# A change to a kernel

A Trainium2 kernel in raw Bass. Each change is traced through the code before it is run; then its result is given, and at the end why.

## The inputs

From the reference program:

~~~python
kernel_name = 'mk_gnn_resnorm_d2_gnn_r32_08b7fe'
_drawn_inputs = setup_inputs
def setup_inputs(seed: int=0):
    np.random.seed(seed)
    _w = jnp.asarray
    def _rec_inputs():
        import jax
        import jax.numpy as jnp
        _gk = jax.random.key(seed)
        x = -0.0002117 + 1 * jax.random.normal(jax.random.fold_in(_gk, 1), (3125, 256), jnp.float32)
        src = jax.random.randint(jax.random.fold_in(_gk, 2), (50000,), 0, 3125, jnp.int32)
        dst = jnp.minimum((3125 * jax.random.uniform(jax.random.fold_in(_gk, 3), (50000,)) ** 2.0).astype(jnp.int32), 99999)
        _o = jnp.argsort(dst, stable=True)
        src = src[_o]
        dst = dst[_o]
        edge_weight = jax.random.uniform(jax.random.fold_in(_gk, 12), (50000,), jnp.float32, 0.0, 1)
        return (x, src, dst, edge_weight)
    x, src, dst, edge_weight = _rec_inputs()
    def _L0_gnn_setup():
        import jax, jax.numpy as jnp
        import numpy as np
        N_NODES = 3125
        N_EDGES = 50000
        IN_FEATS = 256
        OUT_FEATS = 256
        key = jax.random.key(seed)
        k_h, k_norm, k_w, k_b, k_src, k_dst = jax.random.split(key, 6)
        stdv = 1.0 / np.sqrt(OUT_FEATS)
        return {'h': jax.random.normal(k_h, (N_NODES, IN_FEATS), dtype=jnp.float32), 'sym_norm': jax.random.uniform(k_norm, (N_EDGES,), dtype=jnp.float32), 'W': jax.random.uniform(k_w, (IN_FEATS, OUT_FEATS), dtype=jnp.float32, minval=-stdv, maxval=stdv), 'b': jax.random.uniform(k_b, (OUT_FEATS,), dtype=jnp.float32, minval=-stdv, maxval=stdv), 'src': jax.random.randint(k_src, (N_EDGES,), 0, N_NODES, dtype=jnp.int32), 'dst': jax.random.randint(k_dst, (N_EDGES,), 0, N_NODES, dtype=jnp.int32)}
    _L0_gnn_all = _L0_gnn_setup()
    _L0_gnn_in = {k: v for k, v in _L0_gnn_all.items() if k in ('W', 'b')}
    del _L0_gnn_all
    def _L1_gnn_setup():
        import jax, jax.numpy as jnp
        import numpy as np
        N_NODES = 50000
        N_EDGES = 25000
        HIDDEN = 256
        K_HOP = 3
        key = jax.random.key(seed)
        k1, k2, k3, k4 = jax.random.split(key, 4)
        x = jax.random.normal(k1, (N_NODES, HIDDEN), dtype=jnp.float32)
        W = jax.random.normal(k2, (K_HOP, HIDDEN, HIDDEN), dtype=jnp.float32) / jnp.sqrt(HIDDEN).astype(jnp.float32)
        b = jnp.zeros((K_HOP, HIDDEN), dtype=jnp.float32)
        src = jax.random.randint(k3, (N_EDGES,), 0, N_NODES, dtype=jnp.int32)
        dst = jax.random.randint(k4, (N_EDGES,), 0, N_NODES, dtype=jnp.int32)
        return {'x': x, 'W': W, 'b': b, 'src': src, 'dst': dst}
    _L1_gnn_all = _L1_gnn_setup()
    _L1_gnn_in = {k: v for k, v in _L1_gnn_all.items() if k in ('W', 'b')}
    del _L1_gnn_all
    return {'x': x, 'src': src, 'dst': dst, 'edge_weight': edge_weight, 'L0_gnn_W': _L0_gnn_in['W'], 'L0_gnn_b': _L0_gnn_in['b'], 'L1_gnn_W': _L1_gnn_in['W'], 'L1_gnn_b': _L1_gnn_in['b']}
def setup_inputs(seed=0):
    import zlib
    import numpy as np
    out = dict(_drawn_inputs(seed))
    spreads = {'L1_gnn_b': (0.0, 0.1)}
    factors = {'L0_gnn_b': 2.893}
    for name, (base, spread) in spreads.items():
        noise = np.random.default_rng([zlib.crc32(name.encode()), seed]).standard_normal(out[name].shape)
        drawn = base * np.exp(spread * noise) if base else spread * noise
        out[name] = jnp.asarray(drawn.astype(out[name].dtype))
    for name, factor in factors.items():
        out[name] = (out[name] * factor).astype(out[name].dtype)
    return out
~~~

## The kernel

This version passes the check below. Parts that the changes do not touch are left out, as marked.

~~~python
import concourse.bass as bass
from concourse import mybir
from contextlib import ExitStack
F32 = mybir.dt.float32
F16 = mybir.dt.float16
BF16 = mybir.dt.bfloat16
I32 = mybir.dt.int32
ALU = mybir.AluOpType
ACT = mybir.ActivationFunctionType
AX = mybir.AxisListType
P = 128
N, D, E = 3125, 256, 50000
HOPS = 3
NT = -(-N // P)
NLAST = N - (NT - 1) * P
NPAD = NT * P
HALVES = D // P
PARTS = 3
BC = 2
UB = 4
UC = UB * BC
NU = -(-E // (P * UC))
CH = NU * UC
NB = NU * UB
W = 64
WA = 32
ND = 1536
GC = 512
GD = ND // GC
# ... lines 30 to 35 stand in the diff
EXACT = 256.0
EPS = 1e-5
def gnn_program(nc, x, src_c, dst_c, wt_c, dst_r, w0, b0, w1, b1, out):
    ctx = ExitStack()
    with ctx:
        def sb(name, shape, dt):
            return ctx.enter_context(nc.sbuf_tensor(name, shape, dt))
        def ps(name, shape):
            return ctx.enter_context(nc.psum_tensor(name, shape, F32))
        def sem(name):
            return ctx.enter_context(nc.semaphore(name))
        stat_d = nc.dram_tensor("stat_d", (2, NB), F32).ap()
        x1_d = nc.dram_tensor("x1_d", (NPAD, D), F32).ap()
# ... lines 49 to 55 stand in the diff
        key = sb("key", [P, CH], F32)
        tmp = sb("tmp", [P, CH], F32)
# ... lines 58 to 71 stand in the diff
        bi1 = sb("bi1", [P, NB], I32)
        uidx = sb("uidx", [P, NB], F32)
        scf = sb("scf", [P, 4], F32)
        scal = sb("scal", [P, 4], I32)
        thr = sb("thr", [P, 2], F32)
        iotm = sb("iotm", [P, MN], F16)
        iotr = sb("iotr", [P, P], BF16)
        iotw = sb("iotw", [P, W], F32)
        zeros = sb("zeros", [P, GC], BF16)
        ones = sb("ones", [P, P], F32)
        zcol = sb("zcol", [P, 1], F32)
# ... lines 83 to 89 stand in the diff
        acc = sb("acc", [P, HALVES, ACCW], F32)
        rows = sb("rows", [P, UC, PARTS * D], BF16)
        rows_f = rows[:, :, :].bitcast(F32)
# ... lines 93 to 116 stand in the diff
        rs = sb("rs", [P, 4], F32)
        psA = [ps(f"psA{i}", [P, 2 * GC]) for i in range(2)]
# ... lines 119 to 128 stand in the diff
        s_iota = sem("s_iota")
        s_const = sem("s_const")
        s_hist = sem("s_hist")
        s_srow = sem("s_srow")
        s_sd = sem("s_sd")
        s_st = sem("s_st")
        s_scal = sem("s_scal")
        s_dve = sem("s_dve")
        s_tick = sem("s_tick")
        s_viol = sem("s_viol")
        s_vsum = sem("s_vsum")
# ... lines 140 to 146 stand in the diff
                "staged": sem(f"{name}_staged"),
                "hot": sem(f"{name}_hot"),
                "done": sem(f"{name}_done"),
                "added": sem(f"{name}_added"),
                "round": sem(f"{name}_round"),
                "dense": sem(f"{name}_dense"),
                "aggr": sem(f"{name}_aggr"),
                "lin": sem(f"{name}_lin"),
                "xin": [sem(f"{name}_xin{k}") for k in range(4)],
                "free": sem(f"{name}_free"),
                "var": sem(f"{name}_var"),
                "std": sem(f"{name}_std"),
                "nrm": sem(f"{name}_nrm"),
                "vhi": sem(f"{name}_vhi"),
                "rem": sem(f"{name}_rem"),
                "mid": sem(f"{name}_mid"),
                "low": sem(f"{name}_low"),
                "out": [sem(f"{name}_out{k}") for k in range(4)],
                "hpd": sem(f"{name}_hpd"),
# ... lines 166 to 172 stand in the diff
            return eng.value_load(scal[0:1, 1:2], min_val=1, max_val=NU)
        def first_unit_of(eng):
            return eng.value_load(scal[0:1, 2:3], min_val=0, max_val=NU - 1)
        def hop_units_of(eng):
            return eng.value_load(scal[0:1, 3:4], min_val=1, max_val=NU)
        def first_block_loops(eng, unit, ahead=None, after_build=None, after=None):
            eng.wait_ge(s_scal, 1)
            rounds = rounds_of(eng)
            nbu = build_units_of(eng)
            with eng.Fori(0, rounds) as j:
                if ahead:
                    ahead(j)
                with eng.Fori(0, nbu) as u:
                    unit(u, j * NU + u, j * nbu + u, j, nbu)
                if after_build:
                    after_build(j * nbu + nbu, j, nbu)
                with eng.If(nbu < NU):
                    with eng.Fori(nbu, NU) as u:
                        unit(u, j * NU + u, None, j, nbu)
                if after:
                    after(j * NU + NU, j)
        def hop_loops(eng, unit, ahead=None, after=None):
            rounds = rounds_of(eng)
            first = first_unit_of(eng)
            units = hop_units_of(eng)
            with eng.Fori(0, rounds) as j:
                if ahead:
                    ahead(j)
                with eng.Fori(0, units) as i:
                    u = nc.s_assert_within(first + i, 0, NU - 1, skip_runtime_bounds_check_because="first + units = NU")
# ... lines 203 to 211 stand in the diff
            sp.dma_start(drow_i[:, :], dst_r).then_inc(s_inr, 16)
            sp.dma_start(src[:, :], src_c).then_inc(s_in, 16)
            sp.dma_start(dst_i[:, :], dst_c).then_inc(s_in, 16)
            sp.dma_start(wt[:, :], wt_c).then_inc(s_in, 16)
            sp.wait_ge(s_srow, 1)
            sp.dma_start(stat_d.rearrange("k (p j) -> p k j", j=BC), srow[:, :, :]).then_inc(s_sd, 16)
# ... lines 218 to 223 left out
            for f in range(HOPS + 1):
                s = S[f]
                last = f == HOPS
                source = x if f == 0 else x1_d
                def load(t):
                    k, n = t % 4, tile_rows(t)
                    if t >= 4:
                        sp.wait_ge(s["free"], t - 3)
                    if t == NT - 1 and f == 0:
                        sp.wait_ge(s_const, 2)
                    sp.dma_start(xin[0:n, k, :], source[t * P:t * P + n, :]).then_inc(s["xin"][k], 16)
# ... lines 235 to 249 stand in the diff
                if f == 0 or last:
                    for k in range(4):
                        sp.wait_ge(s["out"][k], 16 * len(range(k, NT, 4)))
                if not last:
                    sp.wait_ge(s["hpd"], 16 * NT)
        @block.gpsimd
        def _(pool):
# ... lines 257 to 273 left out
            def first_unit(u, q, qb, j, nbu):
                for b in range(UB):
                    gather_block(S[0], q, b, x, lambda k: rows_f[:, k, 0:D])
            first_block_loops(pool, first_unit)
            for f in range(1, HOPS + 1):
# ... lines 279 to 282 left out
                pool.wait_ge(s_scal, 2)
                def hop_unit(u, q, j):
                    for b in range(UB):
                        gather_block(s, q, b, hp_d, lambda k: rows[:, k, :])
                hop_loops(pool, hop_unit)
        @block.scalar
        def _(act):
# ... lines 290 to 304 stand in the diff
                last = f == HOPS
# ... lines 306 to 311 stand in the diff
                        nc.scalar.activation(sd[:, t % 4:t % 4 + 1], mv[:, t % 4, 1:2], ACT.Sqrt,
                                             bias=epsc[:, 0:1]).then_inc(s["std"], 1)
                    a = t - 1
                    if not last and 0 <= a < NT:
                        act.wait_ge(s["nrm"], a + 1)
                        if a >= 4:
                            act.wait_ge(s["low"], a - 3)
# ... lines 319 to 328 left out
        def _(dve):
# ... lines 330 to 334 left out
            ops = {"ts": nc.vector.tensor_scalar, "tt": nc.vector.tensor_tensor,
                   "stt": nc.vector.scalar_tensor_tensor, "cp": nc.vector.tensor_copy,
                   "red": nc.vector.tensor_reduce, "set": nc.vector.memset,
                   "rec": nc.vector.reciprocal}
            def v(name, *args, **kw):
                link(ops[name](*args, **kw))
# ... lines 341 to 362 stand in the diff
            v("cp", srcq[:, :], itmp[:, :])
            v("ts", tmp[:, :], dst[:, :], float(NPAD), 64.0, ALU.is_ge, ALU.mult)
            v("tt", srcq_h[:, :], srcq[:, :], tmp[:, :], ALU.add)
# ... lines 366 to 386 stand in the diff
            def per_block(tab):
                return tab[:, :].rearrange("p (b c) -> p b c", c=BC)
            def run_chain(chained, done, steps):
                for i, make in enumerate(steps):
                    make().then_inc(chained, 1)
# ... lines 392 to 484 stand in the diff
            v("ts", thr[:, 0:1], thr[:, 1:2], float(ND), None, ALU.mult)
            v("ts", bt0[:, :], uidx[:, :], float(1 - NU), None, ALU.add)
            v("stt", bt1[:, :], stat[:, 1, :], thr[:, 0:1], bt0[:, :], ALU.is_ge, ALU.mult)
# ... lines 488 to 492 left out
            def tail(f):
                s = S[f]
                last = f == HOPS
                normed = f == 0 or last
                for step in range(NT + 3):
                    t = step
                    if t < NT:
                        k = t % 4
                        dve.wait_ge(s["lin"], t + 1)
                        if t >= 4 and not last:
# ... lines 503 to 510 stand in the diff
                            vec.scalar_tensor_tensor(xp[:, k, :], psW[t % 2][:, 0:D], 0.0, xin[:, k, :],
                                                     ALU.max, ALU.add).then_inc(s["free"], 1)
# ... lines 513 to 532 left out
                    if not last and 0 <= t < NT:
                        k = t % 4
                        dve.wait_ge(s["vhi"], t + 1)
                        vec.tensor_tensor(vv[:, k, :], vv[:, k, :], hp[:, t, 0, :],
                                          ALU.subtract).then_inc(s["rem"], 1)
                    t = step - 3
                    if not last and 0 <= t < NT:
                        k = t % 4
                        dve.wait_ge(s["mid"], t + 1)
                        vec.tensor_tensor(hp[:, t, 2, :], vv[:, k, :], hp[:, t, 1, :],
# ... lines 543 to 571 stand in the diff
                total = hop_loops(dve, hop_unit,
                                  ahead=lambda j: run_chain(s["round"], j * PERH, select), after=hop_close)
                dve.wait_ge(s["added"], total)
                for g in range(GD):
                    dve.wait_ge(s["dense"], g + 1)
                    for h in range(HALVES):
                        dense = psD(g, h)
# ... lines 579 to 591 stand in the diff
                for b in range(UB):
# ... lines 593 to 619 stand in the diff
                    if t >= 2:
                        pe.wait_ge(s["free"] if f in (0, HOPS) else s["nrm"], t - 1)
                    for h in range(HALVES):
                        lhs = acc[:, h, t * P:(t + 1) * P]
# ... lines 624 to 639 stand in the diff
                def hop_unit(q):
                    for b in range(UB):
                        slots = range(b * BC, (b + 1) * BC)
# ... lines 643 to 676 stand in the diff
    import numpy as np
    import concourse.bacc as bacc
# ... lines 679 to 702 left out
~~~

## The check

Each version is built for the chip and then run in the instruction-level simulator with its race detector on. The run must end, and the outputs must be finite and agree with the reference within bounds. A version can fail by a data race, a semaphore race, a deadlock, NaN or inf, wrong values, a read of memory that it has not written, or a refusal by the build. The simulator fills memory that was never written with NaN and refuses most reads of bytes that still belong to an earlier tile.

## Change 1, to the kernel above

~~~diff
--- before.py
+++ after.py
@@ -30,6 +30,7 @@
 AW = ND + WA
 ACCW = NPAD + W
 MN = NT * WA
+LAG = 2
 QSTEP = 5
 STEPS = NT // QSTEP
 PAD_DST = 8000
@@ -49,7 +50,6 @@
         hp_d = nc.dram_tensor("hp_d", (N, PARTS * D), BF16).ap()
         src = sb("src", [P, CH], I32)
         dst_i = sb("dst_i", [P, CH], I32)
-        wt = sb("wt", [P, CH], F32)
         dst = sb("dst", [P, CH], F32)
         dloc = sb("dloc", [P, CH], F32)
         dsel = sb("dsel", [P, CH], F32)
@@ -58,14 +58,12 @@
         srcq = sb("srcq", [P, CH], F32)
         srcq_h = sb("srcq_h", [P, CH], BF16)
         srcr_h = sb("srcr_h", [P, CH], BF16)
-        dstq_h = sb("dstq_h", [P, CH], BF16)
-        dstr_h = sb("dstr_h", [P, CH], BF16)
         srow = sb("srow", [NB // BC, 2, BC], F32)
         stat = sb("stat", [P, 2, NB], F32)
         gbase = sb("gbase", [P, NB], F32)
-        abase = sb("abase", [P, NB], F32)
+        wstep = sb("wstep", [P, NB], F32)
         gtab = sb("gtab", [P, BC + NB], I32)
-        atab = sb("atab", [P, BC + NB], I32)
+        atab = sb("atab", [P, UB + NB], I32)
         bt0 = sb("bt0", [P, NB], F32)
         bt1 = sb("bt1", [P, NB], F32)
         bi0 = sb("bi0", [P, NB], I32)
@@ -83,7 +81,9 @@
         epsc = sb("epsc", [P, 1], F32)
         W0 = sb("W0", [P, HALVES, D], F32)
         W1 = sb("W1", [P, HOPS, HALVES, D], F32)
+        ones_h = sb("ones_h", [P, P], BF16)
         b0s = sb("b0s", [1, D], F32)
+        b0p = sb("b0p", [1, PARTS, D], BF16)
         b1s = sb("b1s", [P, HOPS, D], F32)
         A = sb("A", [P, NT, AW], BF16)
         hp = sb("hp", [P, NT, PARTS, D], BF16)
@@ -93,24 +93,31 @@
         stage = sb("stage", [P, UC], I32)
         hot_1 = sb("hot_1", [P, UC, W], BF16)
         hp_flat = hp[:, :, :, :].rearrange("p q k d -> p (q k d)")
-        at_r = UC * MN
-        at_q = at_r + 2 * UC * P
-        at_w = at_q + 2 * UC * NT
-        hot_m = hp_flat[:, 0:at_r].rearrange("p (k m) -> p k m", k=UC)
-        hot_r = hp_flat[:, at_r:at_q].rearrange("p (h k m) -> p h k m", h=2, k=UC)
-        hot_q = hp_flat[:, at_q:at_w].rearrange("p (h k m) -> p h k m", h=2, k=UC)
-        hot_w = hp_flat[:, at_w:at_w + 2 * UC * W].bitcast(F32).rearrange("p (k m) -> p k m", k=UC)
-        at_t = at_w + 2 * UC * W
-        itmp = hp_flat[:, at_t:at_t + 2 * CH].bitcast(I32)
-        at_d = at_t + 2 * CH
+        at = [0]
+        def in_hp(shape, dt):
+            size = 1
+            for n in shape[1:]:
+                size *= n
+            size *= 2 if dt in (F32, I32) else 1
+            view = hp_flat[0:shape[0], at[0]:at[0] + size]
+            at[0] += size
+            return view if dt is BF16 else view.bitcast(dt)
+        hot_m = in_hp([P, UC, MN], BF16).rearrange("p (k m) -> p k m", k=UC)
+        hot_r = in_hp([P, UC, P], BF16).rearrange("p (k m) -> p k m", k=UC)
+        hot_q = in_hp([P, UC, NT], BF16).rearrange("p (k m) -> p k m", k=UC)
+        hot_w = in_hp([P, UC, W], F32).rearrange("p (k m) -> p k m", k=UC)
+        share_a = in_hp([P, UB, MN], BF16).rearrange("p (b m) -> p b m", b=UB)
+        itmp = in_hp([P, CH], I32)
+        wt = in_hp([P, CH], F32)
+        b0t = in_hp([1, D], F32)
         RD = BC * BC * P
-        drow_i = hp_flat[0:NB // BC, at_d:at_d + 2 * RD].bitcast(I32)
-        drow = hp_flat[0:NB // BC, at_d + 2 * RD:at_d + 4 * RD].bitcast(F32)
+        drow_i = in_hp([NB // BC, RD], I32)
+        drow = in_hp([NB // BC, RD], F32)
         norm = sb("norm", [P, 2, NT], F32)
+        ring = sb("ring", [P, ACCW], F32)
+        indeg = ring[0:1, :]
         viol = sb("viol", [P, 1], F32)
-        xin = sb("xin", [P, 4, D], F32)
-        xp = sb("xp", [P, 4, D], F32)
-        vv = sb("vv", [P, 4, D], F32)
+        xin, xp, vv = (ring[:, i * 4 * D:(i + 1) * 4 * D].rearrange("p (k d) -> p k d", k=4) for i in range(3))
         bst = sb("bst", [P, 4, 6], F32)
         mv = sb("mv", [P, 4, 2], F32)
         sd = sb("sd", [P, 4], F32)
@@ -119,10 +126,15 @@
         psG = ps("psG", [P, GC])
         psH = ps("psH", [P, GC])
         psW = [ps(f"psW{i}", [P, GC]) for i in range(2)]
-        hist = psH[:, 0:2 * NT].rearrange("p (k q) -> p k q", k=2)
-        def shares(f):
-            return [bank[:, 0:HALVES * W].rearrange("p (h d) -> p h d", h=HALVES)
-                    for bank in (psG, psH if f else psW[1])]
+        hist = psH[:, 0:NT]
+        def share_bank(f, i):
+            return psG if i == 0 else (psH if f else psW[1])
+        def share(f, b):
+            at = (b % 2) * HALVES * W
+            return share_bank(f, b // 2)[:, at:at + HALVES * W].rearrange("p (h d) -> p h d", h=HALVES)
+        def share_deg(f, b):
+            at = 2 * HALVES * W + (b % 2) * W
+            return share_bank(f, b // 2)[0:1, at:at + W]
         s_in = sem("s_in")
         s_inr = sem("s_inr")
         s_wts = sem("s_wts")
@@ -140,7 +152,13 @@
         s_deg = sem("s_deg")
         s_norm = sem("s_norm")
         s_bld = sem("s_bld")
+        s_evac = sem("s_evac")
         s_adda = sem("s_adda")
+        s_csum = sem("s_csum")
+        s_ind = sem("s_ind")
+        s_degs = sem("s_degs")
+        s_degr = sem("s_degr")
+        s_b0 = sem("s_b0")
         def phase_sems(name):
             return {
                 "landed": [sem(f"{name}_landed{k}") for k in range(UC)],
@@ -166,7 +184,7 @@
             }
         S = [phase_sems(f"f{k}") for k in range(HOPS + 1)]
         def tile_rows(t):
-            return P if t < NT - 1 else NLAST
+            return NLAST if t == NT - 1 else P
         def rounds_of(eng):
             return eng.value_load(scal[0:1, 0:1], min_val=1, max_val=NPAD // WA + 1)
         def build_units_of(eng):
@@ -203,9 +221,13 @@
                     unit(u, j * units + i, j)
                 if after:
                     after((j + 1) * units, j)
-            return rounds * (units * UB + BC) + 1
+            return rounds * (units * UB + 2) + 1
+        def col_sum(g):
+            return (psA[1][0:1, 0:GC], psA[1][0:1, GC:2 * GC], psG[0:1, 0:GC])[g]
         def psD(g, h):
             return psA[g][:, h * GC:(h + 1) * GC] if g < 2 else psW[h][:, :]
+        OPEN0, CLOSE0 = 14, 3
+        PER0 = OPEN0 + CLOSE0
         block = ctx.enter_context(nc.Block())
         @block.sync
         def _(sp):
@@ -235,15 +257,16 @@
                 if f == 0 or last:
                     for t in range(3):
                         load(t)
-                for t in range(NT):
-                    n = tile_rows(t)
-                    if f == 0 or last:
+                for step in range(NT + 3):
+                    t, n = step, tile_rows(step)
+                    if (f == 0 or last) and t < NT:
                         if t + 3 < NT:
                             load(t + 3)
                         sp.wait_ge(s["nrm"], t + 1)
                         to = x1_d[t * P:t * P + n, :] if f == 0 else out[t * P:t * P + n, :]
                         sp.dma_start(to, xp[0:n, t % 4, :]).then_inc(s["out"][t % 4], 16)
-                    if not last:
+                    t, n = step - 3, tile_rows(step - 3)
+                    if not last and t >= 0:
                         sp.wait_ge(s["low"], t + 1)
                         sp.dma_start(hp_d[t * P:t * P + n, :],
                                      hp[0:n, t, :, :].rearrange("p k d -> p (k d)")).then_inc(s["hpd"], 16)
@@ -290,15 +313,34 @@
             act.wait_ge(s_const, 1)
             nc.scalar.copy(A[:, :, :].rearrange("p q d -> p (q d)").bitcast(F32),
                            zcol[:, 0:1].to_broadcast([P, NT * AW // 2])).then_inc(s_adda, 1)
+            act.sem_inc(s_adda, 2)
+            act.sem_inc(s_evac, 1)
             act.wait_ge(s_in, 48)
+            def stage_block(s, u, q, b):
+                act.wait_ge(s["done"], q * UB + b + 1)
+                nc.scalar.copy(stage[:, b * BC:(b + 1) * BC],
+                               src[:, bass.ds(u * UC + b * BC, BC)]).then_inc(s["staged"], 1)
             def stage_unit(s, u, q):
                 for b in range(UB):
-                    act.wait_ge(s["done"], q * UB + b + 1)
-                    nc.scalar.copy(stage[:, b * BC:(b + 1) * BC],
-                                   src[:, bass.ds(u * UC + b * BC, BC)]).then_inc(s["staged"], 1)
-            first_block_loops(act, lambda u, q, qb, j, nbu: stage_unit(S[0], u, q))
+                    stage_block(s, u, q, b)
+            def evacuate(b, n, j):
+                act.wait_ge(s_bld, n + 1)
+                act.wait_ge(s_adda, n + 1 + j * UB)
+                nc.scalar.copy(share_a[:, (b + 1) % UB, :], psA[(b + 1) % 2][:, 0:MN]).then_inc(s_evac, 1)
+            def first_unit(u, q, qb, j, nbu):
+                for b in range(UB):
+                    stage_block(S[0], u, q, b)
+                    if qb is not None:
+                        evacuate(b, qb * UB + b, j)
+            def close_build(qb, j, nbu):
+                for b in range(UB - 1):
+                    evacuate(b, qb * UB + b, j)
+            def open_round(j):
+                act.wait_ge(S[0]["round"], j * PER0 + OPEN0)
+                act.sem_inc(s_tick, 1)
+            first_block_loops(act, first_unit, ahead=open_round, after_build=close_build)
             act.wait_ge(s_deg, 1)
-            nc.scalar.activation(norm[:, :, :], norm[:, :, :], ACT.Sqrt).then_inc(s_norm, 1)
+            nc.scalar.activation(norm[:, 0, :], norm[:, 0, :], ACT.Sqrt).then_inc(s_norm, 1)
             act.wait_ge(s_norm, 1)
             for f in range(HOPS + 1):
                 s = S[f]
@@ -306,6 +348,9 @@
                 if f > 0:
                     act.wait_ge(s_scal, 2)
                     hop_loops(act, lambda u, q, j: stage_unit(s, u, q))
+                if f == 1:
+                    act.wait_ge(s_deg, 2)
+                    nc.scalar.activation(norm[:, 1, :], norm[:, 1, :], ACT.Sqrt).then_inc(s_norm, 1)
                 for t in range(NT + 2):
                     if (f == 0 or last) and t < NT:
                         act.wait_ge(s["var"], t + 1)
@@ -341,22 +386,22 @@
             nc.vector.memset(zcol[:, :], 0.0).then_inc(s_const, 1)
             v("set", zeros[:, :], 0.0)
             v("set", ones[:, :], 1.0)
+            v("set", ones_h[:, :], 1.0)
             v("set", epsc[:, :], EPS)
             v("set", gtab[:, 0:BC], 0)
-            v("set", atab[:, 0:BC], 0)
+            v("set", atab[:, 0:UB], 0)
             nc.vector.memset(xin[:, :, :], 0.0).then_inc(s_const, 1)
             dve.wait_ge(s_inr, 16)
             v("cp", drow[:, :], drow_i[:, :])
             rows_v = drow[:, :].rearrange("p (j e) -> p j e", j=BC)
             v("red", srow[:, 0, :], rows_v, axis=AX.X, op=ALU.min)
+            v("cp", bi0[0:NB // BC, 0:BC], srow[:, 0, :])
+            v("ts", bi0[0:NB // BC, 0:BC], bi0[0:NB // BC, 0:BC], -2, None, ALU.bitwise_and)
+            v("cp", srow[:, 0, :], bi0[0:NB // BC, 0:BC])
             v("stt", drow[:, :], drow[:, :], float(NPAD), drow[:, :], ALU.is_lt, ALU.mult)
             nc.vector.tensor_reduce(srow[:, 1, :], rows_v, axis=AX.X, op=ALU.max).then_inc(s_srow, 1)
             dve.wait_ge(s_in, 48)
             v("cp", dst[:, :], dst_i[:, :])
-            v("ts", itmp[:, :], dst_i[:, :], 7, None, ALU.arith_shift_right)
-            v("cp", dstq_h[:, :], itmp[:, :])
-            v("ts", itmp[:, :], dst_i[:, :], P - 1, None, ALU.bitwise_and)
-            v("cp", dstr_h[:, :], itmp[:, :])
             v("ts", itmp[:, :], src[:, :], P - 1, None, ALU.bitwise_and)
             v("cp", srcr_h[:, :], itmp[:, :])
             v("ts", itmp[:, :], src[:, :], 7, None, ALU.arith_shift_right)
@@ -366,21 +411,21 @@
             dve.wait_ge(s_st, 16)
             dve.wait_ge(s_iota, 4)
             v("cp", gbase[:, :], stat[:, 0, :])
-            v("ts", abase[:, :], stat[:, 0, :], float(ND), None, ALU.min)
-            v("tt", bt0[:, :], stat[:, 1, :], stat[:, 0, :], ALU.subtract)
-            v("cp", bi0[:, :], bt0[:, :])
-            v("ts", bi0[:, :], bi0[:, :], W.bit_length() - 1, None, ALU.arith_shift_right)
-            v("ts", bt1[:, :], stat[:, 1, :], float(ND - 1), None, ALU.min)
-            v("tt", bt1[:, :], bt1[:, :], stat[:, 0, :], ALU.subtract)
-            v("cp", bi1[:, :], bt1[:, :])
-            v("ts", bi1[:, :], bi1[:, :], WA.bit_length() - 1, None, ALU.arith_shift_right)
-            v("tt", bt0[:, :], bi0[:, :], bi1[:, :], ALU.max)
-            v("red", scf[:, 0:1], bt0[:, :], axis=AX.X, op=ALU.max)
-            v("ts", scf[:, 0:1], scf[:, 0:1], 1.0, 1.0, ALU.add, ALU.max)
             v("ts", bt0[:, :], uidx[:, :], 1.0, None, ALU.add)
             v("stt", bt1[:, :], stat[:, 0, :], float(ND), bt0[:, :], ALU.is_lt, ALU.mult)
             v("red", scf[:, 1:2], bt1[:, :], axis=AX.X, op=ALU.max)
             v("ts", scf[:, 1:2], scf[:, 1:2], 1.0, None, ALU.max)
+            v("ts", wstep[:, :], uidx[:, :], scf[:, 1:2], float(WA - W), ALU.is_lt, ALU.mult)
+            v("ts", wstep[:, :], wstep[:, :], float(W), None, ALU.add)
+            v("tt", bt0[:, :], stat[:, 1, :], stat[:, 0, :], ALU.subtract)
+            v("cp", bi0[:, :], bt0[:, :])
+            v("ts", bi1[:, :], bi0[:, :], WA.bit_length() - 1, None, ALU.arith_shift_right)
+            v("ts", bi0[:, :], bi0[:, :], W.bit_length() - 1, None, ALU.arith_shift_right)
+            v("ts", bt0[:, :], wstep[:, :], float(WA), None, ALU.is_equal)
+            v("tt", bt0[:, :], bt0[:, :], bi1[:, :], ALU.mult)
+            v("tt", bt0[:, :], bt0[:, :], bi0[:, :], ALU.max)
+            v("red", scf[:, 0:1], bt0[:, :], axis=AX.X, op=ALU.max)
+            v("ts", scf[:, 0:1], scf[:, 0:1], 1.0, 1.0, ALU.add, ALU.max)
             nc.vector.tensor_copy(scal[:, 0:2], scf[:, 0:2]).then_inc(s_scal, 1)
             def per_chunk(tab):
                 return tab[:, :].unsqueeze(2).to_broadcast([P, NB, BC])
@@ -392,93 +437,103 @@
                     dve.wait_ge(chained, done + i + 1)
                 dve.sem_inc(s_tick, 1)
             vec = nc.vector
-            open_gather = [
+            open_first = [
                 lambda: vec.tensor_tensor(per_block(dloc), per_block(dst), per_chunk(gbase), ALU.subtract),
                 lambda: vec.tensor_copy(gtab[:, BC:], gbase[:, :]),
-                lambda: vec.memset(shares(0)[0], 0.0),
-                lambda: vec.memset(shares(0)[1], 0.0),
-            ]
-            open_build = [
-                lambda: vec.tensor_tensor(per_block(key), per_block(dst), per_chunk(abase), ALU.subtract),
-                lambda: vec.tensor_scalar(tmp[:, :], key[:, :], 0.0, None, ALU.is_ge),
-                lambda: vec.scalar_tensor_tensor(tmp[:, :], key[:, :], float(WA), tmp[:, :], ALU.is_lt, ALU.mult),
+                lambda: vec.tensor_scalar(atab[:, UB:], gbase[:, :], float(ND), None, ALU.min),
+                lambda: vec.memset(share_bank(0, 0)[:, :], 0.0),
+                lambda: vec.memset(share_bank(0, 1)[:, :], 0.0),
+                lambda: vec.memset(psA[0][:, 0:MN], 0.0),
+                lambda: vec.memset(psA[1][:, 0:MN], 0.0),
+                lambda: vec.memset(share_a[:, 0, :], 0.0),
+                lambda: vec.scalar_tensor_tensor(key[:, :], srcq[:, :], float(WA), dloc[:, :], ALU.mult, ALU.add),
+                lambda: vec.tensor_scalar(tmp[:, :], dloc[:, :], 0.0, None, ALU.is_ge),
                 lambda: vec.scalar_tensor_tensor(tmp[:, :], dst[:, :], float(ND), tmp[:, :], ALU.is_lt, ALU.mult),
-                lambda: vec.scalar_tensor_tensor(key[:, :], srcq[:, :], float(WA), key[:, :], ALU.mult, ALU.add),
+                lambda: vec.scalar_tensor_tensor(tmp[:, :], dloc[:, :], float(WA), tmp[:, :], ALU.is_lt, ALU.mult),
                 lambda: vec.scalar_tensor_tensor(key[:, :], key[:, :], 1.0, tmp[:, :], ALU.add, ALU.mult),
                 lambda: vec.tensor_scalar(key[:, :], key[:, :], -1.0, None, ALU.add),
-                lambda: vec.tensor_copy(atab[:, BC:], abase[:, :]),
-                lambda: vec.memset(psA[0][:, 0:MN], 0.0),
-                lambda: vec.memset(psA[1][:, 0:MN], 0.0),
             ]
-            next_gather = [lambda: vec.tensor_scalar(gbase[:, :], gbase[:, :], float(W), float(NPAD), ALU.add, ALU.min)]
-            next_build = [
-                lambda: vec.tensor_scalar(abase[:, :], abase[:, :], float(WA), float(ND), ALU.add, ALU.min),
+            close_first = [
+                lambda: vec.tensor_tensor(gbase[:, :], gbase[:, :], wstep[:, :], ALU.add),
+                lambda: vec.tensor_scalar(gbase[:, :], gbase[:, :], float(NPAD), None, ALU.min),
                 lambda: vec.memset(srcq_h[:, :], -1.0),
-                lambda: vec.memset(dstq_h[:, :], -1.0),
             ]
-            PER0 = len(open_gather) + len(open_build) + len(next_gather) + len(next_build)
+            assert (len(open_first), len(close_first)) == (OPEN0, CLOSE0)
             def starts(tab, at, n, most):
                 _, regs = nc.values_load_multi_w_load_instructions(
                     tab[0:1, bass.ds(at, n)], engines=[mybir.EngineType.DVE], min_val=0, max_val=most,
                     skip_runtime_bounds_check_because="the starts are clamped to it")
                 return regs
-            def add_gather(f, b, start, n):
+            def add_gather(f, b, start, n, width):
                 s = S[f]
                 dve.wait_ge(s["added"], n + 1)
-                win = acc[:, :, bass.ds(start, W)]
-                vec.tensor_tensor(win, win, shares(f)[b % 2], ALU.add).then_inc(s["added"], 1)
-            def add_build(b, start, n):
-                dve.wait_ge(s_adda, n + 1)
+                win = acc[:, :, bass.ds(start, width)]
+                vec.tensor_tensor(win, win, share(f, b)[:, :, 0:width], ALU.add).then_inc(s["added"], 1)
+                if f == 1:
+                    dve.wait_ge(s_degs, n + 1)
+                    win = indeg[:, bass.ds(start, width)]
+                    vec.tensor_tensor(win, win, share_deg(f, b)[:, 0:width], ALU.add).then_inc(s_degs, 1)
+            def add_last_pair(f, gst, q, j, width):
+                dve.wait_ge(S[f]["done"], q * UB + UB)
+                for i in range(2):
+                    add_gather(f, 2 + i, gst[i], q * UB + j * 2 + i, width)
+            def add_first_pair(f, gst, q, j, width):
+                dve.wait_ge(S[f]["done"], q * UB + 2 + UB)
+                for i in range(2):
+                    add_gather(f, i, gst[2 + i], q * UB + j * 2 + 2 + i, width)
+            def add_build(b, start, n, j):
+                dve.wait_ge(s_evac, n + 1 + j * (UB - 1))
+                dve.wait_ge(s_adda, n + 3 + j * UB)
                 win = A[:, :, bass.ds(start, WA)]
-                share = psA[b % 2][:, 0:MN].rearrange("p (q d) -> p q d", d=WA)
-                vec.tensor_tensor(win, win, share, ALU.add).then_inc(s_adda, 1)
+                vec.tensor_tensor(win, win, share_a[:, b, :].rearrange("p (q d) -> p q d", d=WA),
+                                  ALU.add).then_inc(s_adda, 1)
             def first_unit(u, q, qb, j, nbu):
                 s = S[0]
-                gst = starts(gtab, u * UB, UB, NPAD)
-                ast = starts(atab, u * UB, UB, ND) if qb is not None else None
+                width = W if qb is None else WA
                 for b in range(UB):
                     c0 = b * BC
-                    dve.wait_ge(s["done"], q * UB + b + 3)
-                    add_gather(0, b, gst[b], q * UB + j * BC + b)
-                    if ast is not None:
-                        dve.wait_ge(s_bld, qb * UB + b + 1)
-                        add_build(b, ast[b], qb * UB + j * BC + b)
+                    dve.wait_ge(s["done"], q * UB + b + 1)
                     cols = bass.ds(u * UC + c0, BC)
-                    for h, (tq, tr) in enumerate(((srcq_h, srcr_h), (dstq_h, dstr_h))):
-                        vec.tensor_tensor(hot_r[:, h, c0:c0 + BC, :],
-                                          iotr[:, :].unsqueeze(1).to_broadcast([P, BC, P]),
-                                          tr[:, cols].unsqueeze(2).to_broadcast([P, BC, P]), ALU.is_equal)
-                        vec.tensor_tensor(hot_q[:, h, c0:c0 + BC, :],
-                                          iotr[:, 0:NT].unsqueeze(1).to_broadcast([P, BC, NT]),
-                                          tq[:, cols].unsqueeze(2).to_broadcast([P, BC, NT]), ALU.is_equal)
+                    vec.tensor_tensor(hot_r[:, c0:c0 + BC, :], iotr[:, :].unsqueeze(1).to_broadcast([P, BC, P]),
+                                      srcr_h[:, cols].unsqueeze(2).to_broadcast([P, BC, P]), ALU.is_equal)
+                    vec.tensor_tensor(hot_q[:, c0:c0 + BC, :], iotr[:, 0:NT].unsqueeze(1).to_broadcast([P, BC, NT]),
+                                      srcq_h[:, cols].unsqueeze(2).to_broadcast([P, BC, NT]), ALU.is_equal)
                     for c in range(BC):
                         col = bass.ds(u * UC + c0 + c, 1)
-                        if ast is not None:
+                        if qb is not None:
                             vec.tensor_scalar(hot_m[:, c0 + c, :], iotm[:, :], key[:, col], None, ALU.is_equal)
-                        last = vec.tensor_scalar(hot_w[:, c0 + c, :], iotw[:, :], dloc[:, col], wt[:, col],
-                                                 ALU.is_equal, ALU.mult)
+                        last = vec.tensor_scalar(hot_w[:, c0 + c, 0:width], iotw[:, 0:width], dloc[:, col],
+                                                 wt[:, col], ALU.is_equal, ALU.mult)
                     last.then_inc(s["hot"], 1)
+                    if b == 0:
+                        gst = starts(gtab, u * UB, UB, NPAD)
+                        ast = starts(atab, u * UB, UB, ND) if qb is not None else None
+                    if b == 1:
+                        add_last_pair(0, gst, q, j, width)
+                    if qb is not None:
+                        add_build(b, ast[b], qb * UB + b, j)
+                    if b == UB - 1:
+                        add_first_pair(0, gst, q, j, width)
             def close_build(qb, j, nbu):
-                ast = starts(atab, nbu * UB, BC, ND)
-                for b in range(BC):
-                    dve.wait_ge(s_bld, qb * UB + b + 1)
-                    add_build(b, ast[b], qb * UB + j * BC + b)
+                ast = starts(atab, nbu * UB, UB, ND)
+                for b in range(UB):
+                    add_build(b, ast[b], qb * UB + b, j)
             def close_gather(f, q, j):
-                gst = starts(gtab, NU * UB, BC, NPAD)
-                for b in range(BC):
-                    dve.wait_ge(S[f]["done"], q * UB + b + 3)
-                    add_gather(f, b, gst[b], q * UB + j * BC + b)
+                add_last_pair(f, starts(gtab, NU * UB, 2, NPAD), q, j, W)
             def first_close(q, j):
                 close_gather(0, q, j)
-                run_chain(S[0]["round"], j * PER0 + len(open_gather + open_build), next_gather + next_build)
-            first_block_loops(
-                dve, first_unit,
-                ahead=lambda j: run_chain(S[0]["round"], j * PER0, open_gather + open_build),
-                after_build=close_build, after=first_close)
+                run_chain(S[0]["round"], j * PER0 + OPEN0, close_first)
+            dve.wait_ge(s_wts, 64)
+            v("cp", b0p[:, 0, :], b0s[:, :])
+            v("tt", b0t[:, :], b0s[:, :], b0p[:, 0, :], ALU.subtract)
+            v("cp", b0p[:, 1, :], b0t[:, :])
+            vec.tensor_tensor(b0p[:, 2, :], b0t[:, :], b0p[:, 1, :], ALU.subtract).then_inc(s_b0, 1)
+            first_block_loops(dve, first_unit, ahead=lambda j: run_chain(S[0]["round"], j * PER0, open_first),
+                              after_build=close_build, after=first_close)
             dve.wait_ge(s_hist, 1)
-            v("ts", norm[:, :, :], hist, 1.0, None, ALU.max)
-            vec.reciprocal(norm[:, :, :], norm[:, :, :]).then_inc(s_deg, 1)
-            v("red", viol[:, :], hist[:, 0, :], axis=AX.X, op=ALU.max)
+            v("ts", norm[:, 0, :], hist, 1.0, None, ALU.max)
+            vec.reciprocal(norm[:, 0, :], norm[:, 0, :]).then_inc(s_deg, 1)
+            v("red", viol[:, :], hist, axis=AX.X, op=ALU.max)
             vec.tensor_scalar(viol[:, :], viol[:, :], EXACT, None, ALU.is_gt).then_inc(s_viol, 1)
             dve.wait_ge(s_vsum, 1)
             v("ts", thr[:, 1:2], psH[:, P:P + 1], 0.0, None, ALU.is_equal)
@@ -503,8 +558,6 @@
                             dve.wait_ge(s["vhi"], t - 3)
                         if t >= 4 and normed:
                             dve.wait_ge(s["out"][k], 16 * (t // 4))
-                        if t < 4 and f == 1:
-                            dve.wait_ge(S[0]["out"][k], 16 * len(range(k, NT, 4)))
                         if normed:
                             dve.wait_ge(s["xin"][k], 16 * (t // 4 + 1))
                         if f == 0:
@@ -543,29 +596,44 @@
                                           ALU.subtract).then_inc(s["low"], 1)
             ops["bn"] = nc.vector.bn_stats
             tail(0)
+            for k in range(4):
+                dve.wait_ge(S[0]["out"][k], 16 * len(range(k, NT, 4)))
+            dve.wait_ge(S[0]["low"], NT)
+            v("set", indeg[:, ND:], 0.0)
+            for g in range(GD):
+                dve.wait_ge(s_csum, g + 1)
+                last = vec.tensor_scalar(indeg[:, g * GC:(g + 1) * GC], col_sum(g), thr[0:1, 1:2], None, ALU.mult)
+            last.then_inc(s_ind, 1)
+            dve.wait_ge(s_ind, 1)
+            dve.sem_inc(s_degs, 1)
             select = [
                 lambda: vec.tensor_tensor(per_block(dloc), per_block(dst), per_chunk(gbase), ALU.subtract),
                 lambda: vec.tensor_scalar(tmp[:, :], dst[:, :], thr[:, 0:1], None, ALU.is_ge),
                 lambda: vec.scalar_tensor_tensor(dsel[:, :], dloc[:, :], 1.0, tmp[:, :], ALU.add, ALU.mult),
                 lambda: vec.tensor_scalar(dsel[:, :], dsel[:, :], -1.0, None, ALU.add),
                 lambda: vec.tensor_copy(gtab[:, BC:], gbase[:, :]),
-                lambda: vec.memset(shares(1)[0], 0.0),
-                lambda: vec.memset(shares(1)[1], 0.0),
+                lambda: vec.memset(share_bank(1, 0)[:, :], 0.0),
+                lambda: vec.memset(share_bank(1, 1)[:, :], 0.0),
             ]
+            next_gather = [
+                lambda: vec.tensor_scalar(gbase[:, :], gbase[:, :], float(W), float(NPAD), ALU.add, ALU.min)]
             PERH = len(select) + len(next_gather)
             for f in range(1, HOPS + 1):
                 s = S[f]
                 v("cp", gbase[:, :], stat[:, 0, :])
                 def hop_unit(u, q, j):
-                    gst = starts(gtab, u * UB, UB, NPAD)
                     for b in range(UB):
-                        dve.wait_ge(s["done"], q * UB + b + 3)
-                        add_gather(f, b, gst[b], q * UB + j * BC + b)
+                        dve.wait_ge(s["done"], q * UB + b + 1)
                         for c in range(BC):
                             k = b * BC + c
                             last = vec.tensor_scalar(hot_1[:, k, :], iotr[:, 0:W],
                                                      dsel[:, bass.ds(u * UC + k, 1)], None, ALU.is_equal)
                         last.then_inc(s["hot"], 1)
+                        if b == 0:
+                            gst = starts(gtab, u * UB, UB, NPAD)
+                        if b == 1:
+                            add_last_pair(f, gst, q, j, W)
+                    add_first_pair(f, gst, q, j, W)
                 def hop_close(q, j):
                     close_gather(f, q, j)
                     run_chain(s["round"], j * PERH + len(select), next_gather)
@@ -579,13 +647,20 @@
                         win = acc[:, h, g * GC:(g + 1) * GC]
                         vec.scalar_tensor_tensor(win, dense, thr[:, 1:2], win, ALU.mult,
                                                  ALU.add).then_inc(s["aggr"], 1)
+                if f == 1:
+                    dve.wait_ge(s_degs, total)
+                    dve.sem_inc(s_degr, 1)
+                    dve.wait_ge(s_degr, 2)
+                    v("ts", norm[:, 1, :], psH[:, 0:NT], 1.0, None, ALU.max)
+                    vec.reciprocal(norm[:, 1, :], norm[:, 1, :]).then_inc(s_deg, 1)
+                    dve.wait_ge(s_norm, 2)
                 tail(f)
         @block.tensor
         def _(pe):
             mm = nc.tensor.matmul
             pe.wait_ge(s_const, 2)
             mm(psH[:, :], zeros[:, 0:P], zeros[:, :], start=True, stop=False)
-            pe.sem_inc(s_bld, 2)
+            pe.sem_inc(s_bld, 3)
             pe.sem_inc(S[0]["done"], UB)
             def first_unit(u, q, qb, j, nbu):
                 s = S[0]
@@ -593,27 +668,32 @@
                     slots = range(b * BC, (b + 1) * BC)
                     pe.wait_ge(s["hot"], q * UB + b + 1)
                     for k in slots:
-                        for h in range(2):
-                            mm(hist[:, h, :], hot_r[:, h, k, :], hot_q[:, h, k, :], start=False, stop=False)
+                        mm(hist, hot_r[:, k, :], hot_q[:, k, :], start=False, stop=False)
                     if qb is not None:
+                        pe.wait_ge(s_evac, qb * UB + b + 3 + j * (UB - 1))
                         for k in slots:
                             for a, z in ((0, GC), (GC, MN)):
-                                last = mm(psA[b % 2][:, a:z], hot_r[:, 0, k, :], hot_m[:, k, a:z],
+                                last = mm(psA[b % 2][:, a:z], hot_r[:, k, :], hot_m[:, k, a:z],
                                           start=k == slots[0], stop=k == slots[-1])
                         last.then_inc(s_bld, 1)
                     for k in slots:
                         pe.wait_ge(s["landed"][k], q * 16 + 16)
+                    if b % 2 == 0:
+                        pe.wait_ge(s["added"], q * UB + j * 2 + b + 1)
+                    width = W if qb is None else WA
                     for h in range(HALVES):
                         for k in slots:
-                            last = mm(shares(0)[b % 2][:, h, :], rows_f[:, k, h * P:(h + 1) * P], hot_w[:, k, :],
-                                      start=k == slots[0], stop=k == slots[-1])
+                            last = mm(share(0, b)[:, h, 0:width], rows_f[:, k, h * P:(h + 1) * P],
+                                      hot_w[:, k, 0:width], start=k == slots[0], stop=k == slots[-1])
                     last.then_inc(s["done"], 1)
             first_block_loops(pe, first_unit)
             mm(psH[:, :], zeros[:, 0:P], zeros[:, :], start=False, stop=True).then_inc(s_hist, 1)
             pe.wait_ge(s_viol, 1)
             mm(psH[:, P:P + 1], ones[:, :], viol[:, :], start=True, stop=True).then_inc(s_vsum, 1)
             pe.wait_ge(s_wts, 64)
-            pe.wait_ge(S[0]["added"], rounds_of(pe) * (NU * UB + BC) + 1)
+            pe.wait_ge(s_b0, 1)
+            pe.wait_ge(s_scal, 1)
+            pe.wait_ge(S[0]["added"], rounds_of(pe) * (NU * UB + 2) + 1)
             def tail(f):
                 s = S[f]
                 for t in range(NT):
@@ -624,16 +704,20 @@
                         rhs = W1[:, f - 1, h, :] if f else W0[:, h, :]
                         last = mm(psW[t % 2][:, 0:D], lhs, rhs, start=h == 0, stop=bool(f) and h == HALVES - 1)
                     if f == 0:
-                        last = mm(psW[t % 2][:, 0:D], ones[0:1, 0:P], b0s[0:1, :], start=False, stop=True)
+                        for part in range(PARTS):
+                            last = mm(psW[t % 2][:, 0:D], ones_h[0:1, 0:P], b0p[:, part, :], start=False,
+                                      stop=part == PARTS - 1)
                     last.then_inc(s["lin"], 1)
             tail(0)
+            pe.wait_ge(s_adda, rounds_of(pe) * (build_units_of(pe) * UB + UB) + 3)
+            for g in range(GD):
+                for q in range(NT):
+                    last = mm(col_sum(g), ones_h[:, 0:1], A[:, q, g * GC:(g + 1) * GC], start=q == 0, stop=q == NT - 1)
+                last.then_inc(s_csum, 1)
             for f in range(1, HOPS + 1):
                 s = S[f]
                 prev = S[f - 1]
-                pe.wait_ge(prev["low"], NT)
-                pe.wait_ge(prev["free"] if f == 1 else prev["nrm"], NT)
                 if f == 1:
-                    pe.wait_ge(s_adda, rounds_of(pe) * (build_units_of(pe) * UB + BC) + 1)
                     pe.wait_ge(s_scal, 2)
                 pe.sem_inc(s["done"], UB)
                 units = pe.snap(rounds_of(pe) * hop_units_of(pe))
@@ -643,34 +727,59 @@
                         pe.wait_ge(s["hot"], q * UB + b + 1)
                         for k in slots:
                             pe.wait_ge(s["landed"][k], q * 16 + 16)
+                        if b % 2 == 0:
+                            pe.wait_ge(s["added"], q * UB + b + 1)
+                        if f == 1:
+                            for k in slots:
+                                mm(share_deg(f, b), ones_h[:, 0:1], hot_1[:, k, :],
+                                   start=k == slots[0], stop=k == slots[-1])
                         for h in range(HALVES):
                             for k in slots:
                                 for part in range(PARTS):
                                     at = part * D + h * P
-                                    last = mm(shares(f)[b % 2][:, h, :], rows[:, k, at:at + P], hot_1[:, k, :],
+                                    last = mm(share(f, b)[:, h, :], rows[:, k, at:at + P], hot_1[:, k, :],
                                               start=k == slots[0] and part == 0,
                                               stop=k == slots[-1] and part == PARTS - 1)
                         last.then_inc(s["done"], 1)
+                def dense_step(g, k):
+                    if g == 0:
+                        pe.wait_ge(prev["low"], k * QSTEP + QSTEP)
+                    for i in range(QSTEP):
+                        q = k * QSTEP + i
+                        for part in range(PARTS):
+                            for h in range(HALVES):
+                                mm(psD(g, h), hp[:, bass.ds(q, 1), part, h * P:(h + 1) * P],
+                                   A[:, bass.ds(q, 1), g * GC:(g + 1) * GC], start=False, stop=False)
+                def dense_and_unit(g, k, q):
+                    dense_step(g, k)
+                    with pe.If(q < units):
+                        hop_unit(q)
                 for g in range(GD):
+                    if g == 1 and f == 1:
+                        pe.wait_ge(s_ind, 1)
+                    if g == GD - 1:
+                        pe.wait_ge(prev["free"] if f == 1 else prev["nrm"], NT)
                     for h in range(HALVES):
                         mm(psD(g, h), zeros[:, 0:P], zeros[:, :], start=True, stop=False)
-                    with pe.Fori(0, STEPS) as k:
-                        for i in range(QSTEP):
-                            q = k * QSTEP + i
-                            for part in range(PARTS):
-                                for h in range(HALVES):
-                                    mm(psD(g, h), hp[:, bass.ds(q, 1), part, h * P:(h + 1) * P],
-                                       A[:, bass.ds(q, 1), g * GC:(g + 1) * GC],
-                                       start=False, stop=False)
-                        turn = pe.snap(k + g * STEPS)
-                        with pe.If(turn < units):
-                            hop_unit(turn)
+                    if g == 0:
+                        with pe.Fori(0, LAG) as k:
+                            dense_step(g, k)
+                        with pe.Fori(0, STEPS - LAG) as q:
+                            dense_and_unit(g, q + LAG, q)
+                    else:
+                        with pe.Fori(0, STEPS) as k:
+                            dense_and_unit(g, k, pe.snap(k + (g * STEPS - LAG)))
                     for h in range(HALVES):
                         last = mm(psD(g, h), zeros[:, 0:P], zeros[:, :], start=False, stop=True)
                     last.then_inc(s["dense"], 1)
-                with pe.If(units > GD * STEPS):
-                    with pe.Fori(GD * STEPS, units) as q:
+                with pe.If(units > GD * STEPS - LAG):
+                    with pe.Fori(GD * STEPS - LAG, units) as q:
                         hop_unit(q)
+                if f == 1:
+                    pe.wait_ge(s_degr, 1)
+                    for t in range(NT):
+                        last = mm(psH[:, t:t + 1], indeg[:, t * P:(t + 1) * P], ones[0:1, 0:1], start=True, stop=True)
+                    last.then_inc(s_degr, 1)
                 pe.wait_ge(s["aggr"], GD * HALVES)
                 tail(f)
 def kernel(x, src, dst, edge_weight, L0_gnn_W, L0_gnn_b, L1_gnn_W, L1_gnn_b):
~~~

### Trace

1. Hunks in order.
- Constants: LAG=2. NT=25, UC=8, NU=49, NB=196, CH=392, MN=800, ACCW=3264, STEPS=5.
- Buffers: `wt`, `dstq_h`, `dstr_h`, `abase` go. `wstep`, `ones_h`, `b0p` arrive. `atab` gets a UB lead.
- `in_hp` lays scratch over `hp`. `ring` holds `xin`, `xp`, `vv` and, in row 0, `indeg`.
- PSUM: `hist` loses its dst half. Two blocks share a bank, plus `share_deg`.
- Semaphores: s_evac, s_csum, s_ind, s_degs, s_degr, s_b0.
- SP delays the `hp_d` store by three steps. ACT evacuates psA into `share_a`.
- DVE: even starts, `wstep`, pairwise adds, `indeg`. PE: new waits, bf16 bias, column sums, lagged dense steps, degree transpose.

2. Space. SBUF per partition: -1568 (`wt`) -1568 (two dst tables) +8 +768 (`ring` 13056 against 12288) +256 +1536 = -568 bytes, so it shrinks. Scratch in `hp`, in bf16 elements: 6400+1024+200+1024+3200+784+784+512+1024+1024 = 15976, below 19200. Each F32 or I32 offset (7624, 11848, 12632, 13416, 13928, 14952) is even, so 4-byte aligned. PSUM is 4+1+1+2 = 8 banks, as before.

3. Does `share_a` rotate correctly? s_evac starts at 1, s_bld at 3, s_adda at 3.
- Unit 0, j=0: `evacuate(0,0)` waits bld 1 and copies zeroed psA[1] to share_a[1]. Then psA[0] goes to [2] and psA[1] to [3]. evac is now 4.
- PE block 0 waits `qb * UB + b + 3` = 3, after the zero copy of psA[0]. Block 1 waits 4, after psA[1]'s.
- `evacuate(3,3)` waits bld 4, which is block 0 built, and adda 4, which is DVE's add of the zeroed share_a[0].
- Block 2 waits 5, after that evacuation. Block 3 waits 6, the evacuation of block 1 by ACT's unit 1.
- `add_build` 4 waits evac 5, which is share_a[0] holding block 0, at the start `atab[4]`. The UB lead makes `ast[b]` the previous unit's block b.

Every number lands on the intended event.

4. Does that pipeline deadlock? In unit q, DVE at b=1 waits done 4q+4, all of unit q-1. PE block 3 of q-1 needs evac n=4q. That evacuation needs `stage_block` at done 4q+1 (block 0 of q-1), bld 4q+1 (block 1 of q-1), and adda 4q+1, already met. PE blocks 0 and 1 of q-1 need only earlier hots and adds. The chain ends. At round close ACT makes three evacuations and DVE four adds: evac per round is 4nbu+3, adda 4nbu+4. These match `j * (UB - 1)`, `j * UB` and PE's final `+ 3`. In a new round ACT waits `j * PER0 + OPEN0` = 14 steps, and `open_first` has 14 entries, so its zero copies follow the psA memsets.

5. s_adda begins with a copy's +1 and `act.sem_inc(s_adda, 2)`. PSUM's page in the Trainium skill warns that a sequencer increment can fire before the earlier engine work completes. Could a wait pass with A unzeroed? DVE's first add waits `n + 3` = 3, which needs all three counts, the copy's included. ACT's waits for 1 and 2 guard only `share_a`, not A. Closed by `dve.wait_ge(s_adda, n + 3 + j * UB)`.

6. Gather pairs. `gst[0:2]` are blocks 4u-2 and 4u-1; `gst[2:4]` are 4u and 4u+1. The last pair has n=4q+2j and 4q+2j+1; the first pair +2 and +3. Close adds two, so a round makes 4*49+2 adds; PE's total agrees.
- PE block 0 waits added 4q+2j+1 before reusing psG. Block 2 waits +3, before reusing psW[1].
- DVE reads psW[1] at b=1 after done 4q+4, and psG after done 4q+6, while PE is on the other bank.

No shared-bank access is left unordered.

7. Width. Build blocks write 32 columns, yet the first W-wide unit adds 64 of the preceding block. Are columns 32-63 defined? `memset(share_bank(0, 0)[:, :], 0.0)` and its partner zero both banks every round, and `start=True` clears bits, not data. They read as zero.

8. In hops PE waits only `q * UB + b + 1`, without 2j. With j=1, 4q+1 is reached before the first pair of q-1 is added. Does PE then overwrite psG early? PE also waits `hot` 4q+1, and DVE issues that hot, with its increment, after `add_first_pair` of q-1. The skill calls VectorE's queue strict FIFO; these are completed reads, not a read-after-write. For b=2 the hot comes after `add_last_pair`. The degree adds lie in the same stretches. The weak count is covered.

9. Windows. Build units step by 32, others by 64. Rounds take `bi1` where wstep is 32 and `bi0` elsewhere. Key uses `dloc`, and `atab` is min(gbase, ND). Where gbase>=ND the `dst < ND` mask gives key -1. Otherwise the starts agree. A's width of 1568 holds start 1536+32; acc's 3264 holds 3200+64. All 196 blocks hold real edges (195*256=49920<50000), so no start is 8000. The -2 mask works on int32.

10. `indeg` over xin/xp/vv. DVE writes it after all S[0] `out` counts and `low` NT; its own ops read xin. `indeg[:, ND:]` is zeroed through 3264, and three column sums fill 0-1535. col_sum uses psA[1]'s two banks and psG. PE first waits the s_adda total, so ACT has finished with psA. PE rewrites psA[1] at g=1 only after s_ind. DVE memsets psG after its own read. Later tail(1) writes vv only after s_degr 2, and SP loads xin for f=3 only after S[2]'s hpd. The removed t<4 wait is replaced.

11. Degree end: DVE waits degs total, raises s_degr to 1; PE, having finished units and dense, transposes into psH with K=1 fp32 operands, raises it to 2. DVE writes `norm[:,1]`, ACT's square root is its second s_norm. There is no cycle, since aggr precedes these. Padded dst 8000 never hits a window; dst<ND comes from A. The tail lines using norm are partly hidden.

12. Dense lag: g=0 does k=0,1 bare, then q=0..2; g=1 gives 3..7; g=2 8..12; the rest begin at 13. `low` k*5+5 covers tiles through 5k+4. psW at g=2 waits free or nrm NT. Hop units need hp_d, whose stores need only matmuls PE has already issued. SP's steps 0..27 store tile 24 with 53 rows.

13. Bias: `b0p` is a three-way bf16 split; PE waits s_b0. `b0t` is scratch read only by that chain, which precedes any tail write of `hp`. The loads behind s_wts are in left-out lines.

14. No fault was found. The riskiest new access is PE overwriting a shared psG/psH bank in later hop rounds, closed by `pe.wait_ge(s["hot"], q * UB + b + 1)`. Remaining doubt sits in s_adda's mixed initial increments and the left-out lines. The forecast is a pass.

Verdict before the run: it passes the check (chance of passing: 80 in 100).

### Result

The version passed the check.

## Why change 1 passed

A near version failed with a data race:

~~~text
RaceCondition: Single-core race (core 0)
WRITE(ring) without proper synchronization with prior op READ(ring) which is DVE instruction #1653, but this WRITE is only synchronized with DVE instructions through #1651.
Prior Instruction I-3139 : DVE TensorTensor wait:S[f0_mid]>=25 out=[dt.bfloat16@hp_set+18944:[[19200, 128], [1, 256]]] in=[dt.float32@ring_set+2048:[[3264, 128], [1, 256]], dt.bfloat16@hp_set+18688:[[19200, 128], [1, 256]]] op=AluOpType.subtract  update:S[f0_low]++1
Current Instruction I-3144 : DVE Memset wait:S[f0_out3]>=96 out=[dt.float32@ring_set+1536:[[3264, 1], [1, 1728]]] mode=Const constant=0  update:S[s_dve]++1
~~~

From that version to this one:

~~~diff
--- before.py
+++ after.py
@@ -599,4 +599,5 @@
             for k in range(4):
                 dve.wait_ge(S[0]["out"][k], 16 * len(range(k, NT, 4)))
+            dve.wait_ge(S[0]["low"], NT)
             v("set", indeg[:, ND:], 0.0)
             for g in range(GD):
~~~

The riskiest place is the `ring` overlay. `indeg` is row 0 of `ring`, and `xin`, `xp`, `vv` lie over the same bytes. `v("set", indeg[:, ND:], 0.0)` clears elements 1536 to 3263. That covers slots 2 and 3 of `xp` (1536 to 2047) and all of `vv` (2048 to 3071).

The near version had the four `out` waits but lacked `dve.wait_ge(S[0]["low"], NT)`. Its message names the pair: instruction #1653, the subtract that waits `f0_mid` >= 25, reads `vv` slot 0 at ring+2048 (t=24, 24 % 4 = 0) and raises `f0_low`. The memset then writes 1728 elements from 1536, ordered only through #1651. The `out` waits prove the stores of `xp` ended. The stores wait on `nrm`, so they say nothing about that last read of `vv`, which comes later in `tail(0)`.

Both are DVE instructions, yet the message demands synchronization: queue order alone did not count for the checker. `low` reaches 25 only when the last subtract completes, so the wait for `NT` orders the memset after #1653. Likely #1651 is the last `rem` subtract, known through `mid`. The rule comes from the message. Whether the chip would be harmed without the wait was not run.

The trace in hindsight. The forecast was right. Step 10 decided it: it tied the write of `indeg` to "all S[0] `out` counts and `low` NT", and the near run shows the second to be essential. It did not work out the overlap, elements 1536 to 3263 against `vv` at 2048 to 3071, or name the last subtract as the reader. Step 14 ranked another access, the hop-round bank reuse, as riskiest.

One sentence of step 4 is too narrow: PE blocks 0 and 1 of unit q-1 also wait on `s_evac` and `landed`, not only on hots and adds. Those two evacuations need no block later than unit q-2, so the chain still ends. The pass settles, for the simulator, the doubt over s_adda's mixed initial increments; the doubt over hop bank reuse it settles only for the rounds that ran. Steps 11 and 13 leaned on left-out lines (the tail's use of `norm`, the loads behind `s_wts`).

To carry over. When a new buffer is laid over tiles of an earlier phase, find the last reader of each overlapped byte, on the writing engine too, and check that a wait that proves that reader complete, or, for an instruction of the writing engine itself, an explicit drain, precedes the first write; a wait on stores of a neighbouring tile does not cover it.
